# A change to a kernel

A Trainium2 kernel in raw Bass. Each change is traced through the code before it is run; then its result is given, and at the end why.

## The inputs

From the reference program:

~~~python
kernel_name = 'mk_decoder_postln_d2_seqx_r8_0c5b99'
~~~

The reference program's inputs, by name, type and shape:

~~~text
x: float32 [32, 64, 128]
ctx_1024: float32 [32, 64, 128]
L0_attn_Wq: float32 [128, 128]
L0_attn_Wk: float32 [128, 128]
L0_attn_Wv: float32 [128, 128]
L0_attn_Wo: float32 [128, 128]
L0_xattn_Wq: float32 [128, 128]
L0_xattn_Wk: float32 [128, 128]
L0_xattn_Wv: float32 [128, 128]
L0_xattn_Wp: float32 [128, 128]
L0_xattn_bp: float32 [128]
L0_xattn_ln_g: float32 [8]
L0_xattn_ln_b: float32 [8]
L0_ffn_w_gate: float32 [352, 128]
L0_ffn_w_up: float32 [352, 128]
L0_ffn_w_down: float32 [128, 352]
L1_attn_cpe1_w: float32 [128, 1, 3]
L1_attn_cpe1_b: float32 [128]
L1_attn_norm1_g: float32 [128]
L1_attn_norm1_b: float32 [128]
L1_attn_in_w: float32 [128, 128]
L1_attn_in_b: float32 [128]
L1_attn_actp_w: float32 [128, 128]
L1_attn_actp_b: float32 [128]
L1_attn_dwc_w: float32 [128, 1, 3]
L1_attn_dwc_b: float32 [128]
L1_attn_qk_w: float32 [128, 256]
L1_attn_qk_b: float32 [256]
L1_attn_lepe_w: float32 [128, 1, 3]
L1_attn_lepe_b: float32 [128]
L1_attn_out_w: float32 [128, 128]
L1_attn_out_b: float32 [128]
L1_attn_cpe2_w: float32 [128, 1, 3]
L1_attn_cpe2_b: float32 [128]
L1_attn_norm2_g: float32 [128]
L1_attn_norm2_b: float32 [128]
L1_attn_fc1_w: float32 [128, 512]
L1_attn_fc1_b: float32 [512]
L1_attn_fc2_w: float32 [512, 128]
L1_attn_fc2_b: float32 [128]
L1_xattn_Wq: float32 [128, 128]
L1_xattn_bq: float32 [128]
L1_xattn_Wk: float32 [128, 128]
L1_xattn_bk: float32 [128]
L1_xattn_Wv: float32 [128, 128]
L1_xattn_bv: float32 [128]
L1_xattn_Wo: float32 [128, 128]
L1_xattn_bo: float32 [128]
L1_ffn_W_router: float32 [128, 8]
L1_ffn_W_gate: float32 [8, 128, 256]
L1_ffn_b_gate: float32 [8, 256]
L1_ffn_W_up: float32 [8, 128, 256]
L1_ffn_b_up: float32 [8, 256]
L1_ffn_W_out: float32 [8, 256, 128]
L1_ffn_b_out: float32 [8, 128]
~~~

## The kernel

This version passes the check below. Parts that the changes do not touch are left out, as marked.

~~~python
from contextlib import ExitStack
import numpy as np
import concourse.bass as bass
from concourse import mybir
F32 = mybir.dt.float32
BF16 = mybir.dt.bfloat16
I32 = mybir.dt.int32
U32 = mybir.dt.uint32
ALU = mybir.AluOpType
ACT = mybir.ActivationFunctionType
AX = mybir.AxisListType.X
B, S, D = 32, 64, 128
H, DK = 16, 8
P = 128
TILES = 2
TOK = TILES * P
SEQ = TOK // S
XBANK = -(-SEQ * 128 // 512)
CHUNKS = B * S // TOK
GROUPS, GH = 4, 4
PAIRS = H // 2
EPS = 1e-5
FFN, FFN_PAD, BLOCK = 352, 384, 16
KC = FFN_PAD // P
HID = 512
EXPERTS, EM = 8, 256
ABOVE_TIE = float(np.float32(1.0 - 2.0 ** -23))
MAGIC = 1.5 * 2.0 ** 22
COLS = ["x_ln_g", "x_ln_b", "cpe1_b", "n1_g", "n1_b", "in_b", "actp_b", "dwc_b", "q_b", "k_b", "lepe_b",
        "out_b", "cpe2_b", "n2_g", "n2_b", "fc2_b", "bq", "bk", "bv",
        "cpe1_w0", "cpe1_w1", "cpe1_w2", "dwc_w0", "dwc_w1", "dwc_w2", "lepe_w0", "lepe_w1", "lepe_w2",
        "cpe2_w0", "cpe2_w1", "cpe2_w2"]
COL = {n: k for k, n in enumerate(COLS)}
MATS = ["a0_q", "a0_qs", "a0_k", "a0_ks", "a0_v", "a0_o", "a1_q", "a1_k", "a1_v", "a1_o",
        "in", "actp", "q", "k", "out", "a2_q", "a2_k", "a2_v", "a2_o"]
MAT = {n: k for k, n in enumerate(MATS)}
TABLES = [("ident", P), ("rope", P), ("diag", P), ("cos_q", S), ("sin_q", S), ("cos_k", S), ("sin_k", S),
          ("head", H), ("member", GH), ("iota", EXPERTS)]
TAB, _w = {}, 0
for _n, _c in TABLES:
    TAB[_n] = (_w, _w + _c)
    _w += _c
TABLE_W = _w
WINDOW = 12
def spans_of(numbers):
    spans = []
    for n in sorted(numbers):
        if spans and spans[-1].stop == n:
            spans[-1] = range(spans[-1].start, n + 1)
        else:
            spans.append(range(n, n + 1))
    return spans
def tile_phases(parts, last):
    return [0.3 + sum(w for k, w in enumerate(parts) if 0 <= u - k < TILES) for u in range(TILES + last)]
Q = TILES / 4
ATTENTION_TILES = tile_phases([2.6, 0.9, 2.1, 0.3, 0.5], 5)
PHASES = {
# ... lines 58 to 61 left out
    "linear": [w * Q for w in (2.0, 3.0, 1.5, 5.0, 3.5, 2.5, 4.0, 2.0, 2.0, 4.0, 3.0, 1.5, 2.0, 3.5, 2.5, 4.0)],
    "experts": [1.0 * Q, 3.5, 3.5] + [2.6 * Q] * (2 * EXPERTS) + [3.0 * Q],
    "weights": [4.0, 1.0, 4.0],
}
FRONT = PHASES["a0"] + PHASES["a1"] + PHASES["ffn"]
BACK = PHASES["linear"] + PHASES["a2"] + PHASES["experts"]
def weave(front, back):
    at = []
    for half, costs in ((0, front), (1, back)):
        done = 0.0
        for c in costs:
            at.append(((done + c / 2) / sum(costs), half))
            done += c
    return [half for _, half in sorted(at)]
def run(front, back, order):
    halves = (front, back)
    for half in order:
        next(halves[half])
    for h in halves:
        assert next(h, "done") == "done", "a phase is left"
def nothing():
    return
    yield
class Half:
    pass
def decoder(nc, x_in, ctx_in, mats_in, cols_in, fp4_gu_in, fp4_d_in, fc1_in, fc1b_in, fc2_in, bp_in, bo_in,
            router_in, wg_in, wu_in, eb_in, wo_in, bout_in, tables_in, cmask_in, identb_in, out):
    with ExitStack() as ctx:
        def sb(name, shape, dt=F32):
            return ctx.enter_context(nc.sbuf_tensor(name, shape, dt))
        def sem(name):
            return ctx.enter_context(nc.semaphore(name))
        cleared = []
        def signal(name):
            s = sem(name)
            cleared.append(s)
            return s
        mats = sb("mats", [P, len(MATS), P])
        cols = sb("cols", [P, len(COLS)])
        tabs = sb("tabs", [P, TABLE_W])
        cmask = sb("cmask", [P, S], BF16)
        identb = sb("identb", [P, P], BF16)
        fp4_gu = sb("fp4_gu", [P, 2 * KC, P])
        fp4_d = sb("fp4_d", [P, FFN_PAD])
        gu_w = sb("gu_w", [P, 2 * FFN_PAD])
        d_w = sb("d_w", [P, KC, P])
        fc1 = sb("fc1", [P, HID])
        fc1b = sb("fc1b", [P, HID // P])
        fc2 = sb("fc2", [P, HID // P, P])
        bp = sb("bp", [P, P])
        bo = sb("bo", [P, P])
        router = sb("router", [P, EXPERTS])
        wg = sb("wg", [P, EXPERTS, EM])
        wu = sb("wu", [P, EXPERTS, EM])
        eb = sb("eb", [P, 2, EXPERTS * 2])
        wo = sb("wo", [P, EXPERTS * 2, P])
        bout = sb("bout", [EXPERTS, P])
        cw1 = sb("cw1", [P, 2])
        minus_half = sb("minus_half", [P, TILES])
        eps = sb("eps", [P, TILES])
        xin = sb("xin", [P, TILES, P])
        cin = sb("cin", [P, TILES, P])
        xout = sb("xout", [P, TILES, P])
        def half(name, bank):
            h = Half()
            h.bank = bank
            h.x = sb(name + "x", [P, TILES, P])
            h.xT = sb(name + "xT", [P, TOK])
            h.cT = sb(name + "cT", [P, TOK])
            h.resid = sb(name + "resid", [P, TILES, P])
            h.qT = sb(name + "qT", [P, TOK])
            h.kT = sb(name + "kT", [P, TOK])
            h.q4 = sb(name + "q4", [P, GROUPS, TOK])
            h.k4 = sb(name + "k4", [P, SEQ, GH, S])
            h.v2_all = sb(name + "v2", [P, SEQ * H + WINDOW - 2, DK + 1])
            h.v2 = h.v2_all[:, 0:SEQ * H, :].rearrange("p (b h) e -> p b h e", h=H)
            h.probs = sb(name + "probs", [P, 2, H, S])
            h.pT = sb(name + "pT", [P, 2, PAIRS, P])
            h.row_max = sb(name + "row_max", [P, 2, H])
            h.rden = sb(name + "rden", [P, 2, H])
            h.heads = sb(name + "heads", [P, 2, P])
            h.headsT = sb(name + "headsT", [P, 2, P])
            h.r = sb(name + "r", [P, 2, P])
            h.st = sb(name + "st", [P, 2, 6])
            h.mv = sb(name + "mv", [P, 2, 2])
            h.rs = sb(name + "rs", [P, 2])
            h.xt_turned = signal(name + "xt_turned")
            h.xt_here = signal(name + "xt_here")
            h.summed = signal(name + "summed")
            h.stat = signal(name + "stat")
            h.mean_here = signal(name + "mean_here")
            h.eps_added = signal(name + "eps_added")
            h.rstd_here = signal(name + "rstd_here")
            h.x_new = signal(name + "x_new")
            h.resid_here = signal(name + "resid_here")
            h.q_proj = signal(name + "q_proj")
            h.k_proj = signal(name + "k_proj")
            h.v_proj = signal(name + "v_proj")
            h.q_here = signal(name + "q_here")
            h.k_here = signal(name + "k_here")
            h.q4_here = signal(name + "q4_here")
            h.k4_here = signal(name + "k4_here")
            h.v2_here = signal(name + "v2_here")
            h.scores = signal(name + "scores")
            h.max_here = signal(name + "max_here")
            h.shifted = signal(name + "shifted")
            h.exped = signal(name + "exped")
            h.p_turned = signal(name + "p_turned")
            h.pT_here = signal(name + "pT_here")
            h.mixed = signal(name + "mixed")
            h.den_here = signal(name + "den_here")
            h.heads_here = signal(name + "heads_here")
            h.heads_turned = signal(name + "heads_turned")
            h.headsT_here = signal(name + "headsT_here")
            h.projected = signal(name + "projected")
            return h
        F, K = half("f_", 0), half("b_", 4)
        t_cos = sb("t_cos", [P, TOK])
        t_sin = sb("t_sin", [P, TOK])
        qk = sb("qk", [P, 2, TILES * H, DK])
        qk2 = sb("qk2", [P, 2, TILES * H, DK])
        qks = sb("qks", [P, 2 * TILES * H])
        qkv = sb("qkv", [P, 2 * TILES * H])
        qky = sb("qky", [P, 2 * TILES * H])
        qkt = sb("qkt", [P, 2 * TILES * H])
        QW = 2 * KC * P
        qmax = sb("qmax", [P, QW // BLOCK])
        qrcp = sb("qrcp", [P, QW // BLOCK])
        qv = sb("qv", [P, QW])
        qe = sb("qe", [P, QW])
        xq = sb("xq", [P, TILES, P])
        sg = sb("sg", [P, 2, FFN])
        hq = sb("hq", [P, 2, FFN_PAD])
        hT = sb("hT", [P, 2, FFN_PAD])
        a0 = sb("a0", [P, TOK])
        a1 = sb("a1", [P, TOK])
        nt = sb("nt", [P, TILES, P])
        nst = sb("nst", [P, TILES, 6])
        nmv = sb("nmv", [P, TILES, 2])
        nrs = sb("nrs", [P, TILES])
        xn = sb("xn", [P, TOK])
        act_res = sb("act_res", [P, TOK])
        y0 = sb("y0", [P, TOK])
        y1 = sb("y1", [P, TOK])
        xi = sb("xi", [P, TOK])
        e_q = sb("e_q", [P, TOK])
        e_k = sb("e_k", [P, TOK])
        l_q = sb("l_q", [P, TOK])
        l_k = sb("l_k", [P, TOK])
        q_rope = sb("q_rope", [P, TOK])
        k_rope = sb("k_rope", [P, TILES, P])
        vz = sb("vz", [P, TILES, 2, P])
        kvd = sb("kvd", [P, SEQ, P])
        ksum = sb("ksum", [P, SEQ])
        kmd = sb("kmd", [P, SEQ, H])
        zden = sb("zden", [P, TILES * H])
        att = sb("att", [P, TILES, P])
        lep = sb("lep", [P, TOK])
        gel = sb("gel", [P, HID // P, TOK])
        lg = sb("lg", [P, TILES, EXPERTS])
        top = sb("top", [P, TILES, 8])
        topi = sb("topi", [P, TILES, 8], U32)
        topf = sb("topf", [P, TILES, 2])
        small = sb("small", [P, TILES, 4])
        ew = sb("ew", [P, TILES, EXPERTS])
        ew2 = sb("ew2", [P, TILES, EXPERTS])
        ewT = sb("ewT", [EXPERTS, TOK])
        esg = sb("esg", [P, 2, TOK])
        ehid = sb("ehid", [P, 2, 2, TOK])
        acc = sb("acc", [P, TILES, P])
        ps = ctx.enter_context(nc.psum_tensor("ps", [P, 8, 512], F32))
        def col(name):
            return cols[:, COL[name]:COL[name] + 1]
        def mat(name):
            return mats[:, MAT[name], :]
        def tab(name):
            a, b = TAB[name]
            return tabs[:, a:b]
        def seqs(t):
            return t.rearrange("p (b n) -> p b n", n=S)
        def tile(t):
            return slice(P * t, P * t + P)
        ident = tab("ident")
        mats_here = sem("mats_here")
        tabs_here = sem("tabs_here")
        fp4_here = sem("fp4_here")
        biases_here = sem("biases_here")
        late_here = sem("late_here")
# ... lines 250 to 327 left out
        ENGINES = ("pe", "act", "dve", "pool")
        through = {e: signal("through_" + e) for e in ENGINES}
        opened = {e: sem("opened_" + e) for e in ENGINES}
        spans = spans_of([s.num for s in cleared])
        BOTH = weave(FRONT, BACK)
        FIRST = weave(FRONT, PHASES["weights"])
        LAST = weave([], BACK)
        block = ctx.enter_context(nc.Block())
        @block.sync
        def _(sp):
            def tiles(dram, c):
                return dram.rearrange("(c t p) d -> c p t d", t=TILES, p=P)[c]
            def prefetch(c):
                sp.wait_ge(ct_turned, 1)
                sp.sem_clear(c_here)
                sp.dma_start(cin[:, :, :], tiles(ctx_in, c)).then_inc(c_here, 16)
                sp.wait_ge(F.summed, TILES)
                sp.sem_clear(x_here)
                sp.dma_start(xin[:, :, :], tiles(x_in, c)).then_inc(x_here, 16)
            def close_segment():
                for t in through.values():
                    sp.wait_ge(t, 1)
                for span in spans:
                    sp.sem_clear(span)
            def open_segment():
                for t in opened.values():
                    sp.sem_inc(t, 1)
# ... lines 355 to 361 left out
            open_segment()
            sp.dma_start(fp4_gu[:, :, :], fp4_gu_in).then_inc(fp4_here, 16)
            sp.dma_start(fp4_d[:, :], fp4_d_in).then_inc(fp4_here, 16)
            sp.dma_start(bp[:, :], bp_in.partition_broadcast(P)).then_inc(biases_here, 16)
            sp.dma_start(bo[:, :], bo_in.partition_broadcast(P)).then_inc(biases_here, 16)
# ... lines 367 to 369 left out
            for dst, src in late:
                sp.dma_start(dst, src).then_inc(late_here, 16)
            sp.wait_ge(late_here, 16 * len(late))
            sp.wait_ge(xout_free, 16)
            prefetch(1)
# ... lines 375 to 390 left out
        def _(pe):
            def turn_x(h, sub, src, bank):
                for t in range(TILES):
                    if sub:
                        pe.wait_ge(h.x_new, (sub - 1) * TILES + t + 1)
                    ins = pe.transpose(ps[:, bank, tile(t)], src[:, t, :], ident)
                ins.then_inc(h.xt_turned, 1)
            def values(h, src, w, bank):
                for b in range(SEQ):
                    for half in range(2):
                        ins = pe.matmul(ps[S * half:S * half + S, bank + b // 4, tile(b % 4)],
                                        src[:, S * b:S * b + S], mat(w), start=True, stop=True)
                ins.then_inc(h.v_proj, 1)
            def attention_tiles(h, n, sub, causal, w_out):
                B0 = h.bank
                base = n * TILES
                def turn_probs(t, part):
                    pe.wait_ge(h.exped, base + t + 1)
                    if n or t or part:
                        pe.wait_ge(h.pT_here, 2 * (base + t) + part)
                    for j in range(4):
                        ins = pe.transpose(ps[:, B0 + 2, tile(j)],
                                           h.probs[:, t % 2, 8 * part + 2 * j:8 * part + 2 * j + 2, :]
                                           .rearrange("p h k -> p (h k)"), ident)
                    ins.then_inc(h.p_turned, 1)
# ... lines 416 to 429 left out
                for u in range(TILES + 5):
# ... lines 431 to 455 left out
                    if 0 <= u - 2 < TILES:
# ... lines 457 to 462 left out
                        for j in range(PAIRS):
                            for b in range(2):
                                v0 = (2 * t + b) * H + 2 * j
                                ins = pe.matmul(ps[S * b:S * b + S, B0 + 3, 18 * j:18 * j + WINDOW * (DK + 1)],
                                                h.pT[:, t % 2, j, S * b:S * b + S],
                                                h.v2_all[:, v0:v0 + WINDOW, :].rearrange("p h e -> p (h e)"),
                                                start=True, stop=True, skip_group_check=True)
                        ins.then_inc(h.mixed, 1)
                    yield
            def self_attention():
# ... lines 473 to 476 left out
                ins.then_inc(ct_turned, 1)
                turn_x(F, 0, xin, 3)
                yield
                pe.wait_ge(mats_here, 16)
                pe.wait_ge(F.xt_here, 1)
                pe.wait_ge(ct_here, 1)
                pe.matmul(ps[:, 0, 0:TOK], mat("a0_q"), F.xT[:, :], start=True, stop=True)
                pe.matmul(ps[:, 1, 0:TOK], mat("a0_qs"), F.xT[:, :], start=True, stop=True).then_inc(F.q_proj, 1)
                yield
                pe.matmul(ps[:, 2, 0:TOK], mat("a0_k"), F.xT[:, :], start=True, stop=True)
                pe.matmul(ps[:, 3, 0:TOK], mat("a0_ks"), F.xT[:, :], start=True, stop=True).then_inc(F.k_proj, 1)
                yield
                pe.wait_ge(F.q_here, 1)
                values(F, F.xT, "a0_v", 0)
                pe.wait_ge(F.k_here, 1)
                yield
                pe.wait_ge(zeros_set, 1)
                yield from attention_tiles(F, 0, 0, True, "a0_o")
            def cross_attention():
                turn_x(F, 1, F.x, 3)
                yield
                pe.wait_ge(F.xt_here, 2)
                for j, (src, w, sig) in enumerate(((F.xT, "a1_q", F.q_proj), (F.cT, "a1_k", F.k_proj))):
                    for t in range(TILES):
                        ins = pe.matmul(ps[:, j, tile(t)], src[:, tile(t)], mat(w), start=True, stop=True)
                    ins.then_inc(sig, 1)
                values(F, F.cT, "a1_v", 2)
                yield
                yield
                yield
                yield
                pe.wait_ge(hln, 20)
                for j in range(2):
                    for t in range(TILES):
                        ins = pe.transpose(ps[:, j, tile(t)], qk[:, j, H * t:H * t + H, :].rearrange("p h d -> p (h d)"),
                                           ident)
                ins.then_inc(qk_turned, 1)
                yield
                yield from attention_tiles(F, 1, 1, False, "a1_o")
# ... lines 516 to 550 left out
            def ffn_weights():
                yield
                pe.wait_ge(fp4_w_ready, 1)
                for c in range(2 * KC):
                    pe.transpose(ps[:, 4 + c // 4, tile(c % 4)], fp4_gu[:, c, :], ident)
                for c in range(KC):
                    ins = pe.transpose(ps[:, 6, tile(c)], fp4_d[:, tile(c)], ident)
                ins.then_inc(fp4_w_turned, 1)
                yield
                yield
            def turn_tokens(src, bank):
                for t in range(TILES):
                    ins = pe.transpose(ps[:, bank, tile(t)], src[:, tile(t)], ident)
                return ins
            def turn_back(n, bank):
                pe.wait_ge(n_done, n + 1)
                for t in range(TILES):
                    ins = pe.transpose(ps[:, bank, tile(t)], nt[:, t, :], ident)
                ins.then_inc(n_back, 1)
            def linear_block():
# ... lines 571 to 627 left out
                def fc1_part(m):
                    if m >= 2:
                        pe.wait_ge(gelu_here, m - 1)
                    pe.matmul(ps[:, 6 + m % 2, 0:TOK], fc1[:, tile(m)], xn[:, :], start=True, stop=True).then_inc(fc1_done, 1)
                def fc2_part(m):
                    pe.wait_ge(gelu_here, m + 1)
                    return pe.matmul(ps[:, 4, 0:TOK], fc2[:, m, :], gel[:, m, :], start=m == 0, stop=m == HID // P - 1)
                fc1_part(0)
                fc1_part(1)
# ... lines 637 to 642 left out
                fc2_part(2)
                fc2_part(3).then_inc(fc2_done, 1)
                yield
                pe.wait_ge(blk_here, 1)
                for t in range(TILES):
                    ins = pe.transpose(ps[:, 5, tile(t)], y1[:, tile(t)], ident)
                ins.then_inc(K.projected, TILES)
                yield
            def causal_cross_attention():
                turn_x(K, 1, K.x, 7)
                yield
                pe.wait_ge(K.xt_here, 2)
                pe.matmul(ps[:, 4, 0:TOK], mat("a2_q"), K.xT[:, :], start=True, stop=True).then_inc(K.q_proj, 1)
                pe.matmul(ps[:, 5, 0:TOK], mat("a2_k"), K.cT[:, :], start=True, stop=True).then_inc(K.k_proj, 1)
                values(K, K.cT, "a2_v", 6)
                yield
                yield from attention_tiles(K, 0, 1, True, "a2_o")
            def experts():
                turn_x(K, 2, K.x, 7)
                yield
                pe.wait_ge(K.xt_here, 3)
                for t in range(TILES):
                    ins = pe.matmul(ps[:, 6, EXPERTS * t:EXPERTS * t + EXPERTS], K.xT[:, tile(t)], router[:, :],
                                    start=True, stop=True)
                ins.then_inc(logits, 1)
                yield
                yield
                def out_part(e):
                    pe.wait_ge(e_hid, 2 * e + 2)
                    if e:
                        pe.wait_ge(e_acc, TILES * (e + 1))
                    for t in range(TILES):
                        for m in range(2):
                            ins = pe.matmul(ps[:, 6, tile(t)], ehid[:, e % 2, m, tile(t)], wo[:, 2 * e + m, :],
                                            start=m == 0, stop=m == 1)
                    ins.then_inc(e_out, 1)
                for n in range(2 * EXPERTS):
                    if n:
                        pe.wait_ge(e_hid, n)
                    for k, w in enumerate((wg, wu)):
                        ins = pe.matmul(ps[:, 4 + k, 0:TOK], w[:, n // 2, P * (n % 2):P * (n % 2) + P], K.xT[:, :],
                                        start=True, stop=True)
                    ins.then_inc(e_proj, 1)
                    if n == 0:
                        pe.wait_ge(ew_here, 1)
                        for t in range(TILES):
                            ins = pe.transpose(ps[0:EXPERTS, 7, tile(t)], ew[:, t, :], ident)
                        ins.then_inc(ew_turned, 1)
                    if n == 1:
                        pe.wait_ge(ewT_here, 1)
                        for t in range(TILES):
                            ins = pe.matmul(ps[:, 7, tile(t)], ewT[:, tile(t)], bout[:, :], start=True, stop=True)
                        ins.then_inc(bias_mix, 1)
                    if n >= 2 and n % 2 == 0:
                        out_part(n // 2 - 1)
                    yield
                out_part(EXPERTS - 1)
                yield
            def front():
                yield from self_attention()
                yield from cross_attention()
                yield from ffn()
            def back():
                yield from linear_block()
                yield from causal_cross_attention()
                yield from experts()
            def segment(a, b, order):
                pe.wait_ge(opened["pe"], 1)
                pe.sem_clear(opened["pe"])
                run(a, b, order)
                pe.drain().then_inc(through["pe"], 1)
# ... lines 714 to 720 left out
        def _(act):
            def take_x(h, n, bank):
                act.wait_ge(h.xt_turned, n)
                act.activation(h.xT[:, :], ps[:, bank, 0:TOK], ACT.Copy).then_inc(h.xt_here, 1)
            def take_values(h, n, bank):
                act.wait_ge(h.v_proj, n + 1)
                act.wait_ge(zeros_set, 1)
                for half in range(2):
                    rows = slice(S * half, S * half + S)
                    for q in range(XBANK):
                        ins = act.activation(
                            h.v2[rows, 4 * q:4 * q + 4, half::2, 0:DK],
                            ps[rows, bank + q, :].rearrange("p (b j s d) -> p b j s d", b=4, s=2, d=DK)[:, :, :, half, :],
                            ACT.Copy)
                ins.then_inc(h.v2_here, 1)
            def spread_queries(h, n):
                act.wait_ge(h.q_here, n + 1)
                for g in range(GROUPS):
                    rows = slice(32 * g, 32 * g + 32)
                    ins = act.activation(h.q4[rows, g, :], h.qT[rows, :], ACT.Copy)
                ins.then_inc(h.q4_here, 1)
            def spread_keys(h, n):
                act.wait_ge(h.k_here, n + 1)
                for m in range(GH):
                    ins = act.activation(h.k4[:, :, m, :], seqs(h.kT[:, :]), ACT.Copy, scale=tab("member")[:, m:m + 1])
                ins.then_inc(h.k4_here, 1)
            def attention_tiles(h, n, bias=None):
                B0 = h.bank
                base = n * TILES
                def take_probs(t, part):
                    act.wait_ge(h.p_turned, 2 * (base + t) + part + 1)
                    if t >= 2:
                        act.wait_ge(h.mixed, base + t - 1)
                    act.activation(h.pT[:, t % 2, 4 * part:4 * part + 4, :].rearrange("p j q -> p (j q)"), ps[:, B0 + 2, :],
                                   ACT.Copy).then_inc(h.pT_here, 1)
                for u in range(TILES + 5):
                    if 0 <= u - 1 < TILES:
                        take_probs(u - 1, 0)
                    if 0 <= u - 3 < TILES:
                        t = u - 3
                        act.wait_ge(h.heads_turned, base + t + 1)
                        if bias is None:
                            ins = act.activation(h.headsT[:, t % 2, :], ps[:, B0 + 3, 0:P], ACT.Copy)
                        else:
                            ins = act.activation(h.headsT[:, t % 2, :], ps[:, B0 + 3, 0:P], ACT.Identity, bias=bias)
                        ins.then_inc(h.headsT_here, 1)
                    if 0 <= u - 1 < TILES:
                        take_probs(u - 1, 1)
                    if u < TILES:
                        act.wait_ge(h.shifted, base + u + 1)
                        act.activation(h.probs[:, u % 2, :, :], h.probs[:, u % 2, :, :], ACT.Exp).then_inc(h.exped, 1)
                    yield
            def hand_over():
                act.activation(K.x[:, :, :], F.x[:, :, :], ACT.Copy)
                act.activation(K.cT[:, :], F.cT[:, :], ACT.Copy).then_inc(handed, 1)
            def self_attention(with_back):
                if with_back:
                    act.wait_ge(handed, 1)
                act.wait_ge(ct_turned, 1)
                act.activation(F.cT[:, :], ps[:, 0, 0:TOK], ACT.Copy).then_inc(ct_here, 1)
                take_x(F, 1, 3)
                yield
                spread_queries(F, 0)
                yield
                spread_keys(F, 0)
                yield
                take_values(F, 0, 0)
                yield
                yield from attention_tiles(F, 0)
            def cross_attention():
                take_x(F, 2, 3)
                yield
                take_values(F, 1, 2)
                yield
                act.wait_ge(hln, 3)
                act.activation(qk2[:, :, :, :], qk[:, :, :, :], ACT.Square).then_inc(squared, 1)
                yield
                yield
                yield
                act.wait_ge(qk_turned, 1)
                act.activation(F.qT[:, :], ps[:, 0, 0:TOK], ACT.Identity, scale=col("x_ln_g"), bias=col("x_ln_b")).then_inc(F.q_here, 1)
                act.activation(F.kT[:, :], ps[:, 1, 0:TOK], ACT.Identity, scale=col("x_ln_g"), bias=col("x_ln_b")).then_inc(F.k_here, 1)
                spread_queries(F, 1)
                spread_keys(F, 1)
                yield
                yield from attention_tiles(F, 1)
            def ffn():
                yield
                take_x(F, 3, 3)
                yield
                for u in range(TILES + 3):
                    if u < TILES:
                        act.wait_ge(gated, u + 1)
                        if u >= 2:
                            act.wait_ge(hidden, u - 1)
                        act.activation(sg[:, u % 2, :], ps[:, 0, 0:FFN], ACT.Silu).then_inc(silu_here, 1)
                    if 0 <= u - 1 < TILES:
                        t = u - 1
                        act.wait_ge(hq_turned, t + 1)
                        if t >= 2:
                            act.wait_ge(F.projected, 2 * TILES + t - 1)
                        act.activation(hT[:, t % 2, :], ps[:, 2, 0:FFN_PAD], ACT.Copy).then_inc(hT_here, 1)
                    yield
            def ffn_weights():
                yield
                act.wait_ge(fp4_w_turned, 1)
                act.activation(gu_w[:, 0:4 * P], ps[:, 4, :], ACT.Copy)
                act.activation(gu_w[:, 4 * P:6 * P], ps[:, 5, 0:2 * P], ACT.Copy)
                act.activation(d_w[:, :, :], ps[:, 6, 0:KC * P].rearrange("p (c n) -> p c n", n=P),
                               ACT.Copy).then_inc(fp4_w_here, 1)
                yield
                yield
            def linear_block():
# ... lines 834 to 863 left out
                act.wait_ge(roped, 1)
                act.activation(k_rope[:, :, :].rearrange("p t e -> p (t e)"), ps[:, 4, 0:TOK], ACT.Copy).then_inc(rope_here, 1)
                act.wait_ge(roped, 2)
                act.activation(q_rope[:, :], ps[:, 5, 0:TOK], ACT.Copy).then_inc(rope_here, 1)
# ... lines 868 to 876 left out
                act.activation(xn[:, :], ps[:, 5, 0:TOK], ACT.Identity, scale=col("n2_g"), bias=col("n2_b")).then_inc(n_here, 1)
                yield
                for m in range(HID // P):
                    act.wait_ge(fc1_done, m + 1)
                    act.activation(gel[:, m, :], ps[:, 6 + m % 2, 0:TOK], ACT.Gelu, bias=fc1b[:, m:m + 1]).then_inc(gelu_here, 1)
                    if m % 2:
                        yield
                yield
                yield
            def causal_cross_attention():
                take_x(K, 2, 7)
                yield
                take_values(K, 0, 6)
                spread_queries(K, 0)
                spread_keys(K, 0)
                yield
                yield from attention_tiles(K, 0, col("bv"))
            def experts():
                take_x(K, 3, 7)
                yield
                act.wait_ge(rt, 2)
                act.activation(lg[:, :, :], lg[:, :, :], ACT.Exp).then_inc(r_exp, 1)
                yield
                yield
                for n in range(2 * EXPERTS):
                    act.wait_ge(e_proj, n + 1)
                    if n >= 2:
                        act.wait_ge(e_hid, n - 1)
                    act.activation(esg[:, n % 2, :], ps[:, 4, 0:TOK], ACT.Silu, bias=eb[:, 0, n:n + 1]).then_inc(e_silu, 1)
                    if n == 0:
                        act.wait_ge(ew_turned, 1)
                        act.activation(ewT[:, :], ps[0:EXPERTS, 7, 0:TOK], ACT.Copy).then_inc(ewT_here, 1)
                    yield
                yield
            def front(with_back):
                yield from self_attention(with_back)
                yield from cross_attention()
                yield from ffn()
            def back():
                yield from linear_block()
                yield from causal_cross_attention()
                yield from experts()
            def segment(a, b, order, with_back=True):
                act.wait_ge(opened["act"], 1)
                act.sem_clear(opened["act"])
                if with_back:
                    hand_over()
                run(a, b, order)
                act.drain().then_inc(through["act"], 1)
# ... lines 926 to 931 left out
        def _(dve):
            def quantize(src, dst, blocks, sig, count, phase=None):
                n = blocks * BLOCK
                v, e = qv[:, 0:n], qe[:, 0:n]
                v3 = v.rearrange("p (b k) -> p b k", k=BLOCK)
                m, rc = qmax[:, 0:blocks], qrcp[:, 0:blocks]
                def over(t):
                    return t.rearrange("p (b o) -> p b o", o=1).to_broadcast([P, blocks, BLOCK])
# ... lines 940 to 946 left out
                dve.wait_ge(sig, count + 4)
                dve.tensor_scalar(e.bitcast(I32), v.bitcast(I32), 0x7F800000, None, ALU.bitwise_and).then_inc(sig, 1)
                dve.wait_ge(sig, count + 5)
                dve.tensor_scalar(e, e, 1.0, MAGIC, ALU.max, ALU.mult).then_inc(sig, 1)
# ... lines 951 to 956 left out
            def sum_norm(h, sub, t, y, res):
                n = sub * TILES + t + 1
                if n >= 3:
                    dve.wait_ge(h.x_new, n - 2)
                dve.tensor_tensor(h.r[:, t % 2, :], y, res, ALU.add).then_inc(h.summed, 1)
                dve.wait_ge(h.summed, n)
                dve.bn_stats(h.st[:, t % 2, :], h.r[:, t % 2, :]).then_inc(h.stat, 1)
                dve.wait_ge(h.stat, n)
                dve.bn_aggr(h.mv[:, t % 2, :], h.st[:, t % 2, :]).then_inc(h.mean_here, 1)
            def norm_x(h, sub, t, src=None, dst=None):
                dve.wait_ge(h.rstd_here, sub * TILES + t + 1)
                dve.tensor_scalar((h.x if dst is None else dst)[:, t, :], h.r[:, t % 2, :] if src is None else src,
                                  h.mv[:, t % 2, 0:1], h.rs[:, t % 2:t % 2 + 1], ALU.subtract, ALU.mult).then_inc(h.x_new, 1)
            def attention_tiles(h, n, sub, res):
                B0 = h.bank
                base = n * TILES
                for u in range(TILES + 5):
                    if 0 <= u - 4 < TILES:
                        dve.wait_ge(h.projected, sub * TILES + u - 3)
                        if u == 4 and res is h.resid:
                            dve.wait_ge(h.resid_here, 1)
                        sum_norm(h, sub, u - 4, ps[:, B0 + 3, P:2 * P], res[:, u - 4, :])
                    if 0 <= u - 5:
                        norm_x(h, sub, u - 5)
                    if u < TILES:
                        t = u
                        dve.wait_ge(h.scores, base + t + 1)
                        s3 = ps[:, B0:B0 + 2, :].rearrange("p b (h k) -> p (b h) k", k=S)
                        dve.tensor_reduce(h.row_max[:, t % 2, :], s3, AX, ALU.max).then_inc(h.max_here, 1)
                        dve.wait_ge(h.max_here, base + t + 1)
                        if t >= 2:
                            dve.wait_ge(h.p_turned, 2 * (base + t - 2) + 2)
                        dve.tensor_tensor(
                            h.probs[:, t % 2, :, :], s3,
                            h.row_max[:, t % 2, :].rearrange("p (h o) -> p h o", o=1).to_broadcast([P, H, S]),
                            ALU.subtract).then_inc(h.shifted, 1)
                    if 0 <= u - 2 < TILES:
                        t = u - 2
                        dve.wait_ge(h.mixed, base + t + 1)
                        m3 = ps[:, B0 + 3, 0:H * (DK + 1)].rearrange("p (h e) -> p h e", e=DK + 1)
                        inv = h.rden[:, t % 2, :].rearrange("p (h o) -> p h o", o=1)
                        dve.reciprocal(inv, m3[:, :, DK:DK + 1]).then_inc(h.den_here, 1)
                        dve.wait_ge(h.den_here, base + t + 1)
                        dve.tensor_tensor(h.heads[:, t % 2, :].rearrange("p (h d) -> p h d", d=DK), m3[:, :, 0:DK],
                                          inv.to_broadcast([P, H, DK]), ALU.mult).then_inc(h.heads_here, 1)
                    yield
            def rotated(j, sig, dst, here, bank, which):
                dve.wait_ge(sig, 1)
                if j:
                    dve.wait_ge(F.q_here, 1)
                for k, (d, table) in enumerate(((t_cos, "cos_"), (t_sin, "sin_"))):
                    dve.tensor_tensor(seqs(d[:, :]), seqs(ps[:, bank + k, 0:TOK]),
                                      tab(table + which).rearrange("p (o n) -> p o n", o=1).to_broadcast([P, SEQ, S]),
                                      ALU.mult).then_inc(rot, 1)
                dve.wait_ge(rot, 2 * j + 2)
                dve.tensor_tensor(dst[:, :], t_cos[:, :], t_sin[:, :], ALU.add).then_inc(here, 1)
            def self_attention(with_back):
                yield
                rotated(0, F.q_proj, F.qT, F.q_here, 0, "q")
                yield
                rotated(1, F.k_proj, F.kT, F.k_here, 2, "k")
                yield
                yield
                if with_back:
                    dve.wait_ge(handed, 1)
                yield from attention_tiles(F, 0, 0, xin)
            def cross_attention():
                G = 2 * TILES * H
                src = ps[:, 0:2, 0:TOK].rearrange("p j (h d) -> p j h d", d=DK)
                flat = qk[:, :, :, :].rearrange("p j h d -> p (j h) d")
                flat2 = qk2[:, :, :, :].rearrange("p j h d -> p (j h) d")
                def over(t):
                    return t[:, :].rearrange("p (h o) -> p h o", o=1).to_broadcast([P, G, DK])
                def newton(count):
                    dve.wait_ge(hln, count)
                    dve.tensor_tensor(qkt[:, :], qky[:, :], qky[:, :], ALU.mult).then_inc(hln, 1)
                    dve.wait_ge(hln, count + 1)
                    dve.scalar_tensor_tensor(qkt[:, :], qkt[:, :], -0.5, qkv[:, :], ALU.mult, ALU.mult).then_inc(hln, 1)
                    dve.wait_ge(hln, count + 2)
                    dve.scalar_tensor_tensor(qky[:, :], qkt[:, :], 1.5, qky[:, :], ALU.add, ALU.mult).then_inc(hln, 1)
                yield
                dve.wait_ge(F.q_proj, 2)
                dve.wait_ge(F.k_proj, 2)
                dve.tensor_reduce(qks[:, :].rearrange("p (j h) -> p j h", j=2), src, AX, ALU.add).then_inc(hln, 1)
                dve.wait_ge(hln, 1)
                dve.tensor_scalar(qks[:, :], qks[:, :], 1.0 / DK, None, ALU.mult).then_inc(hln, 1)
                yield
                dve.wait_ge(hln, 2)
                dve.tensor_tensor(qk[:, :, :, :], src, qks[:, :].rearrange("p (j h o) -> p j h o", j=2, o=1)
                                  .to_broadcast([P, 2, TILES * H, DK]), ALU.subtract).then_inc(hln, 1)
                dve.wait_ge(squared, 1)
                dve.tensor_reduce(qkv[:, :], flat2, AX, ALU.add).then_inc(hln, 1)
                yield
                dve.wait_ge(hln, 4)
                dve.tensor_scalar(qkv[:, :], qkv[:, :], 1.0 / DK, EPS, ALU.mult, ALU.add).then_inc(hln, 1)
                dve.wait_ge(hln, 5)
                dve.tensor_scalar(qkt[:, :].bitcast(I32), qkv[:, :].bitcast(I32), 1, None, ALU.logical_shift_right).then_inc(hln, 1)
                dve.wait_ge(hln, 6)
                dve.tensor_scalar(qky[:, :].bitcast(I32), qkt[:, :].bitcast(I32), -1.0, float(0x5F3759DF),
                                  ALU.mult, ALU.add).then_inc(hln, 1)
                newton(7)
                newton(10)
                yield
                newton(13)
                newton(16)
                dve.wait_ge(hln, 19)
                dve.tensor_tensor(flat, flat, over(qky), ALU.mult).then_inc(hln, 1)
                yield
                yield
                yield from attention_tiles(F, 1, 1, F.resid)
            def ffn():
# ... lines 1068 to 1073 left out
                for u in range(TILES + 3):
# ... lines 1075 to 1079 left out
                    if u < TILES:
                        t = u
                        dve.wait_ge(silu_here, t + 1)
                        if t >= 2:
                            dve.wait_ge(hq_turned, t - 1)
                        dve.tensor_tensor(hq[:, t % 2, 0:FFN], sg[:, t % 2, :], ps[:, 1, 0:FFN], ALU.mult).then_inc(hidden, 1)
                        dve.wait_ge(hidden, t + 1)
                        if t:
# ... lines 1088 to 1090 left out
                        h3 = hq[:, t % 2, 0:FFN].rearrange("p (b k) -> p b k", k=BLOCK)
                        quantize(h3, h3, FFN // BLOCK, fq, 8 * (t + 1)).then_inc(hq_here, 1)
                    yield
            def ffn_weights():
                dve.wait_ge(fp4_here, 32)
                gu3 = fp4_gu[:, :, :].rearrange("p c (b k) -> p (c b) k", k=BLOCK)
                quantize(gu3, gu3, 2 * KC * P // BLOCK, once, 0).then_inc(once, 1)
                dve.wait_ge(once, 9)
                d3 = fp4_d[:, :].rearrange("p (b k) -> p b k", k=BLOCK)
                quantize(d3, d3, FFN_PAD // BLOCK, once, 9).then_inc(fp4_w_ready, 1)
                dve.wait_ge(fp4_w_ready, 1)
                yield
                yield
                yield
            def taps(n, dst, src, w):
                dve.wait_ge(conv_mid, n + 1)
                dve.scalar_tensor_tensor(seqs(dst)[:, :, 1:S], seqs(src)[:, :, 0:S - 1], col(w + "_w0"),
                                         seqs(dst)[:, :, 1:S], ALU.mult, ALU.add).then_inc(conv_left, 1)
                dve.wait_ge(conv_left, n + 1)
                dve.scalar_tensor_tensor(seqs(dst)[:, :, 0:S - 1], seqs(src)[:, :, 1:S], col(w + "_w2"),
                                         seqs(dst)[:, :, 0:S - 1], ALU.mult, ALU.add).then_inc(conv_done, 1)
# ... lines 1112 to 1125 left out
            def linear_block():
# ... lines 1127 to 1153 left out
                dve.wait_ge(l_den, 1)
                dve.tensor_scalar(zden[:, :], ps[:, 4, 0:TILES * H], 1e-6, None, ALU.add).then_inc(z_here, 1)
                dve.wait_ge(z_here, 1)
                dve.reciprocal(zden[:, :], zden[:, :]).then_inc(z_here, 1)
# ... lines 1158 to 1191 left out
            def causal_cross_attention():
                yield
                dve.wait_ge(K.q_proj, 1)
                dve.tensor_scalar(K.qT[:, :], ps[:, 4, 0:TOK], col("bq"), float(DK) ** -0.5, ALU.add, ALU.mult).then_inc(K.q_here, 1)
                dve.wait_ge(K.k_proj, 1)
                dve.tensor_scalar(K.kT[:, :], ps[:, 5, 0:TOK], col("bk"), None, ALU.add).then_inc(K.k_here, 1)
                yield
                yield from attention_tiles(K, 0, 1, K.resid)
            def experts():
                count = [0]
                def step(ins):
                    count[0] += 1
                    ins.then_inc(rt, 1)
                    dve.wait_ge(rt, count[0])
                def over(t):
                    return t.to_broadcast([P, TILES, EXPERTS])
                def flat(k):
                    return small[:, :, k:k + 1].rearrange("p t o -> p (t o)")
                yield
# ... lines 1211 to 1239 left out
                def add_expert(e):
                    dve.wait_ge(e_out, e + 1)
                    for t in range(TILES):
                        dve.wait_ge(e_acc, TILES * e + t + 1)
                        dve.scalar_tensor_tensor(acc[:, t, :], ps[:, 6, tile(t)], ew[:, t, e:e + 1], acc[:, t, :],
                                                 ALU.mult, ALU.add).then_inc(e_acc, 1)
                for n in range(2 * EXPERTS):
# ... lines 1247 to 1249 left out
                    dve.scalar_tensor_tensor(ehid[:, (n // 2) % 2, n % 2, :], ps[:, 5, 0:TOK], eb[:, 1, n:n + 1],
                                             esg[:, n % 2, :], ALU.add, ALU.mult).then_inc(e_hid, 1)
                    if n == 1:
                        dve.wait_ge(bias_mix, 1)
                        for t in range(TILES):
                            dve.tensor_tensor(acc[:, t, :], ps[:, 7, tile(t)], K.x[:, t, :], ALU.add).then_inc(e_acc, 1)
                    if n >= 2 and n % 2 == 0:
                        add_expert(n // 2 - 1)
# ... lines 1258 to 1260 left out
                for u in range(TILES + 1):
                    if u < TILES:
                        n = 2 * TILES + u + 1
                        dve.wait_ge(e_acc, TILES * EXPERTS + u + 1)
                        dve.wait_ge(K.x_new, n - 2)
                        dve.bn_stats(K.st[:, u % 2, :], acc[:, u, :]).then_inc(K.stat, 1)
                        dve.wait_ge(K.stat, n)
                        dve.bn_aggr(K.mv[:, u % 2, :], K.st[:, u % 2, :]).then_inc(K.mean_here, 1)
# ... lines 1269 to 1271 left out
            def front(with_back):
                yield from self_attention(with_back)
                yield from cross_attention()
                yield from ffn()
            def back():
                yield from linear_block()
                yield from causal_cross_attention()
                yield from experts()
            def segment(a, b, order):
                dve.wait_ge(opened["dve"], 1)
                dve.sem_clear(opened["dve"])
                run(a, b, order)
                dve.drain().then_inc(through["dve"], 1)
# ... lines 1285 to 1294 left out
            dve.tensor_scalar(cw1[:, 0:1], col("cpe1_w1"), 1.0, None, ALU.add)
            dve.tensor_scalar(cw1[:, 1:2], col("cpe2_w1"), 1.0, None, ALU.add).then_inc(zeros_set, 1)
            segment(front(False), ffn_weights(), FIRST)
            with dve.Fori(0, CHUNKS - 1):
# ... lines 1299 to 1302 left out
            def rstd(h, sub, t):
                n = sub * TILES + t + 1
                pool.wait_ge(h.mean_here, n)
                pool.tensor_tensor(h.rs[:, t % 2:t % 2 + 1], h.mv[:, t % 2, 1:2], eps[:, 0:1], ALU.add).then_inc(h.eps_added, 1)
                pool.wait_ge(h.eps_added, n)
                pool.tensor_tensor(h.rs[:, t % 2:t % 2 + 1], h.rs[:, t % 2:t % 2 + 1], minus_half[:, 0:1],
                                   ALU.pow).then_inc(h.rstd_here, 1)
            def block_rstd(n):
                pool.wait_ge(n_mean, n + 1)
                pool.tensor_tensor(nrs[:, :].rearrange("p (t o) -> p t o", o=1), nmv[:, :, 1:2],
                                   eps[:, :].rearrange("p (t o) -> p t o", o=1), ALU.add).then_inc(n_eps, 1)
                pool.wait_ge(n_eps, n + 1)
                pool.tensor_tensor(nrs[:, :], nrs[:, :], minus_half[:, :], ALU.pow).then_inc(n_rstd, 1)
            def residual(h, sub, bias):
                for t in range(TILES):
                    pool.wait_ge(h.x_new, (sub - 1) * TILES + t + 1)
                pool.tensor_tensor(h.resid[:, :, :], h.x[:, :, :],
                                   bias[:, :].rearrange("p (o d) -> p o d", o=1).to_broadcast([P, TILES, P]),
                                   ALU.add).then_inc(h.resid_here, 1)
            def attention_tiles(h, sub):
                for u in range(TILES + 5):
                    if 0 <= u - 4 < TILES:
                        rstd(h, sub, u - 4)
                    yield
# ... lines 1327 to 1357 left out
            def idle():
                for _ in PHASES["weights"]:
                    yield
            def segment(a, b, order):
                pool.wait_ge(opened["pool"], 1)
                pool.sem_clear(opened["pool"])
                run(a, b, order)
                pool.drain().then_inc(through["pool"], 1)
# ... lines 1366 to 1392 left out
    return np.concatenate([t[n].astype(np.float32) for n, _ in TABLES], axis=1), causal, np.eye(P)
def kernel(**inputs):
# ... lines 1395 to 1405 left out
    col = {"x_ln_g": np.tile(a["L0_xattn_ln_g"], H), "x_ln_b": np.tile(a["L0_xattn_ln_b"], H),
# ... lines 1407 to 1414 left out
    def rows(w, chunks):
        return w.reshape(chunks, P, -1).transpose(1, 0, 2)
# ... lines 1417 to 1435 left out
    for name, v in arrays.items():
        v = np.ascontiguousarray(v)
        feed["in_" + name] = v
        aps.append(nc.dram_tensor("in_" + name, v.shape, mybir.dt.from_np(v.dtype), kind="ExternalInput").ap())
    out = nc.dram_tensor("out_x", (B * S, D), F32, kind="ExternalOutput").ap()
# ... lines 1441 to 1444 left out
~~~

## The check

Each version is built for the chip and then run in the instruction-level simulator with its race detector on. The run must end, and the outputs must be finite and agree with the reference within bounds. A version can fail by a data race, a semaphore race, a deadlock, NaN or inf, wrong values, a read of memory that it has not written, or a refusal by the build. The simulator fills memory that was never written with NaN and refuses most reads of bytes that still belong to an earlier tile.

## Change 1, to the kernel above

~~~diff
--- before.py
+++ after.py
@@ -12,7 +12,7 @@
 B, S, D = 32, 64, 128
 H, DK = 16, 8
 P = 128
-TILES = 2
+TILES = 4
 TOK = TILES * P
 SEQ = TOK // S
 XBANK = -(-SEQ * 128 // 512)
@@ -92,6 +92,14 @@
         def sem(name):
             return ctx.enter_context(nc.semaphore(name))
         cleared = []
+        def placed(t, at, *shape):
+            size = int(np.prod(shape))
+            letters = "abc"[:len(t.shape) - 1]
+            flat = t[(slice(None),) * len(t.shape)].rearrange(f"p {' '.join(letters)} -> p ({' '.join(letters)})")
+            assert at + size <= flat.shape[1]
+            names = "uvw"[:len(shape)]
+            return flat[:, at:at + size].rearrange(f"p ({' '.join(names)}) -> p {' '.join(names)}",
+                                                   **dict(zip(names, shape)))
         def signal(name):
             s = sem(name)
             cleared.append(s)
@@ -101,8 +109,6 @@
         tabs = sb("tabs", [P, TABLE_W])
         cmask = sb("cmask", [P, S], BF16)
         identb = sb("identb", [P, P], BF16)
-        fp4_gu = sb("fp4_gu", [P, 2 * KC, P])
-        fp4_d = sb("fp4_d", [P, FFN_PAD])
         gu_w = sb("gu_w", [P, 2 * FFN_PAD])
         d_w = sb("d_w", [P, KC, P])
         fc1 = sb("fc1", [P, HID])
@@ -176,10 +182,12 @@
             h.projected = signal(name + "projected")
             return h
         F, K = half("f_", 0), half("b_", 4)
-        t_cos = sb("t_cos", [P, TOK])
-        t_sin = sb("t_sin", [P, TOK])
-        qk = sb("qk", [P, 2, TILES * H, DK])
-        qk2 = sb("qk2", [P, 2, TILES * H, DK])
+        fp4_gu = placed(K.k4, 0, 2 * KC, P)
+        fp4_d = placed(K.k4, 2 * KC * P, FFN_PAD)
+        t_cos = placed(F.pT, 0, TOK)
+        t_sin = placed(F.pT, TOK, TOK)
+        qk = placed(F.probs, 0, 2, TILES * H, DK)
+        qk2 = placed(F.probs, 2 * TOK, 2, TILES * H, DK)
         qks = sb("qks", [P, 2 * TILES * H])
         qkv = sb("qkv", [P, 2 * TILES * H])
         qky = sb("qky", [P, 2 * TILES * H])
@@ -190,9 +198,9 @@
         qv = sb("qv", [P, QW])
         qe = sb("qe", [P, QW])
         xq = sb("xq", [P, TILES, P])
-        sg = sb("sg", [P, 2, FFN])
+        sg = placed(F.k4, 0, 2, FFN)
         hq = sb("hq", [P, 2, FFN_PAD])
-        hT = sb("hT", [P, 2, FFN_PAD])
+        hT = placed(F.k4, 2 * FFN, 2, FFN_PAD)
         a0 = sb("a0", [P, TOK])
         a1 = sb("a1", [P, TOK])
         nt = sb("nt", [P, TILES, P])
@@ -209,15 +217,15 @@
         l_q = sb("l_q", [P, TOK])
         l_k = sb("l_k", [P, TOK])
         q_rope = sb("q_rope", [P, TOK])
-        k_rope = sb("k_rope", [P, TILES, P])
+        k_rope = placed(K.pT, 2 * TOK, TILES, P)
         vz = sb("vz", [P, TILES, 2, P])
-        kvd = sb("kvd", [P, SEQ, P])
+        kvd = placed(K.pT, 0, SEQ, P)
         ksum = sb("ksum", [P, SEQ])
         kmd = sb("kmd", [P, SEQ, H])
         zden = sb("zden", [P, TILES * H])
-        att = sb("att", [P, TILES, P])
+        att = placed(K.pT, 3 * TOK, TILES, P)
         lep = sb("lep", [P, TOK])
-        gel = sb("gel", [P, HID // P, TOK])
+        gel = placed(K.probs, 0, HID // P, TOK)
         lg = sb("lg", [P, TILES, EXPERTS])
         top = sb("top", [P, TILES, 8])
         topi = sb("topi", [P, TILES, 8], U32)
@@ -225,10 +233,10 @@
         small = sb("small", [P, TILES, 4])
         ew = sb("ew", [P, TILES, EXPERTS])
         ew2 = sb("ew2", [P, TILES, EXPERTS])
-        ewT = sb("ewT", [EXPERTS, TOK])
-        esg = sb("esg", [P, 2, TOK])
-        ehid = sb("ehid", [P, 2, 2, TOK])
-        acc = sb("acc", [P, TILES, P])
+        ewT = placed(K.k4, 3 * TOK, TOK)[0:EXPERTS, :]
+        esg = placed(K.k4, 0, 2, TOK)
+        ehid = placed(K.pT, 0, 2, 2, TOK)
+        acc = placed(K.k4, 2 * TOK, TILES, P)
         ps = ctx.enter_context(nc.psum_tensor("ps", [P, 8, 512], F32))
         def col(name):
             return cols[:, COL[name]:COL[name] + 1]
~~~

### Trace

1. The diff, hunk by hunk.
 - `TILES` 2 → 4. Then TOK = 512, SEQ = 8, XBANK = ceil(1024/512) = 2, CHUNKS = 2048/512 = 4, Q = 1.
 - New helper `placed`: a flat view of an existing tensor, from an offset.
 - `fp4_gu`, `fp4_d` go to K.k4; `t_cos`, `t_sin` to F.pT; `qk`, `qk2` to F.probs.
 - `sg`, `hT` go to F.k4; `k_rope`, `kvd`, `att` to K.pT; `gel` to K.probs.
 - `ewT`, `esg`, `acc` go to K.k4; `ehid` to K.pT. No semaphore is added or removed.

2. Extents. F/K k4 = 8·4·64 = 2048 floats per partition, probs = 2·16·64 = 2048, pT = 2·8·128 = 2048.
 - fp4 pair: 768 + 384 = 1152. t_cos/t_sin: 0..512..1024. qk 0..1024, qk2 1024..2048. sg 0..704, hT 704..1472.
 - kvd 0..1024, k_rope 1024..1536, att 1536..2048. gel 2048. esg 0..1024, acc 1024..1536, ewT 1536..2048. ehid 2048.
 All satisfy `assert at + size <= flat.shape[1]`. The parents have three free dims, so "abc" suffices, and shapes have at most three, so "uvw" suffices.

3. Is there SBUF space? In floats per partition:
 - Constants and io, mats through xout: 13521.
 - One half: six 512 buffers 3072, q4 + k4 4096, v2 138·9 = 1242, probs + pT 4096, row_max/rden 64, heads/headsT/r 768, statistics 18: 13356; two halves 26712.
 - Remaining unplaced buffers, qks through ew2: 12036.
 Sum 52269 floats = 209076 bytes. The Trainium skill's SBUF page gives about 208 KiB usable: about 3,800 bytes remain. Rounding some thirty small tensors costs well under that. The printed allocations fit.

4. PSUM widths. `ps[:, 0, 0:TOK]` is 512 fp32, exactly one 2 KiB bank, and a matmul moves at most 512 columns. `values` writes `bank + b // 4`, so b = 0..3 in the first bank and 4..7 in the second: banks 0,1 (self), 2,3 (cross), 6,7 (causal). `take_values` loops q = 0, 1 over the same banks.
 Bank 1 in self attention was read by `rotated(0, ...)`; `pe.wait_ge(F.q_here, 1)` closes that. Banks 3 and 7 held the transposed x; `pe.wait_ge(F.xt_here, 2)` and `pe.wait_ge(K.xt_here, 2)` close those.
 The last v2 window: v0 = 7·16 + 14 = 126, end 138 = SEQ·H + 10. It fits.

5. Can t_cos/t_sin collide with pT? DVE writes and reads them in `rotated`; the second round waits `F.q_here`. ACT's first `take_probs` comes after `spread_keys`, which waits `F.k_here` ≥ 1, raised by the last add that reads them. The previous chunk's PE reads of pT precede PE's drain into `through`, which sync collects before reopening. Closed.

6. Can qk/qk2 collide with probs? The self-attention probabilities are last read by PE `turn_probs`. DVE's first qk write follows `dve.wait_ge(F.q_proj, 2)`, raised by a later matmul; the TensorE page says matmuls complete in program order. ACT's Square into qk2 waits hln ≥ 3, after that write.
 Afterwards, DVE writes probs slot 0 (exactly qk's bytes) only after `h.scores`, which PE raises after the qk transposes. ACT's read of qk is closed by `squared` ≥ 1. The reduction of qk2 is closed by `dve.wait_ge(hln, 4)` before slot 1 is written.

7. sg and hT over F.k4: k4's readers are the score matmuls. sg is written after `act.wait_ge(gated, u + 1)`, a later PE signal; hT after `hq_turned`. With four tiles the guards go live: u = 2 waits hidden ≥ 1 and u = 3 hidden ≥ 2; hT at t = 2 waits projected ≥ 2·4 + 1 = 9. Each frees the slot being rewritten. `hq`, whose padding columns must persist, stays separate.

8. fp4 weights over K.k4: the sync queue loads them once, and only `ffn_weights` in the first segment uses them. The back half is absent there (`segment(front(False), ffn_weights(), FIRST)`). DVE waits `fp4_here` ≥ 32, PE reads them before its drain, and K.k4's first `spread_keys` is in a later segment. `spread_keys` then writes every k4 element, so no initial contents are needed.

9. Linear-block placements. gel is read by PE fc2; DVE writes K.probs only after later scores. ACT writes K.pT after `p_turned`, later than PE work on kvd, k_rope and att. The att writer, the kvd formation over 1024 columns and whether any constant zeros are needed there lie in omitted `linear_block` lines and are not guessed at.

10. Experts. K.k4's score reads precede `e_proj` on PE, and esg waits `e_proj`; ewT waits `ew_turned`; acc waits `bias_mix`. ehid over K.pT: the mix matmuls read pT earlier on PE, and esg, an input of the ehid write, is produced after e_proj. The exact DVE wait is omitted. esg, acc and ewT do not overlap one another. Final acc reads precede DVE's drain, so the next chunk's spread is ordered.

11. Attention with four tiles, run by hand. DVE t = 2 writes probs slot 0 after p_turned ≥ 2; ACT t = 2 writes pT slot 0 after mixed ≥ 1; t = 3 after p_turned ≥ 4 and mixed ≥ 2. `sum_norm` at t = 2 in sub 0 has n = 3 and waits x_new ≥ 1, produced by `norm_x(0)` at u = 5, one trip earlier. No cycle appears.
 The new meeting is the mix of tile 2 (u = 4), columns 0..234 of bank B0+3, with projection 0 in columns 128..256 read by DVE. At two tiles, mixing ended before projection began. The PE waits ahead of the mix are partly omitted. DVE's order (sum_norm first at u = 4, then the mixed read) accommodates such a wait without deadlock.

12. Phase counts: `tile_phases` yields TILES + 5 = 9, matching the loops. Experts: 3 + 16 + 1 = 20 costs and 20 PE yields. `prefetch` waits `F.summed` ≥ TILES before rewriting xin. Generic counts scale.

13. Nothing printed fails. The riskiest new access is qk2/qk inside F.probs, closed by `dve.wait_ge(F.q_proj, 2)` and the later `h.scores` wait. Residual doubt lies in the omitted linear-block and PE mix lines and the modest space margin. The forecast is that the version passes.

Verdict before the run: it passes the check (chance of passing: 80 in 100).

### Result

The version failed with a data race.

~~~text
PsumBankConflict: PSUM bank conflict (core 0): DVE READ(ps) and the earlier PE WRITE(ps) both use PSUM bank 3, partitions 0-31, and nothing orders them: the earlier instruction is PE instruction #174 and engine DVE is only synchronized with PE instructions through #172.
Prior Instruction I-380 :  PE Matmult wait:S[f_x_new]>=2 out=[dt.float32@ps_set+1664:[[4096, 128], [1, 128]]] in=[dt.float32@tabs_set:[[668, 128], [1, 128]], dt.float32@f_x_set+128:[[512, 128], [1, 128]]] start_tensor_calc=True stop_tensor_calc=True is_transpose=True tile_size=(128, 128) tile_position=(0, 0) 
Current Instruction I-2826 : DVE TensorTensor wait:S[f_x_new]>=2 out=[dt.float32@f_r_set+128:[[256, 128], [1, 128]]] in=[dt.float32@ps_set+1664:[[4096, 128], [1, 128]], dt.float32@xin_set+384:[[512, 128], [1, 128]]] op=AluOpType.add  update:S[f_summed]++1
~~~

## Trying a fix

The message pairs two uses of PSUM bank 3. Offset 1664 is 3·512 + 128. The earlier PE transpose reads `f_x_set+128`: it is t = 1 of `turn_x(F, 1, F.x, 3)`, allowed by `x_new` ≥ 2. The current DVE add reads `xin_set+384`: `sum_norm` for tile 3, reading its projection. It too waits for `x_new` ≥ 2. Nothing makes the transpose wait for that read, and it overwrites the same columns. With `TILES = 2`, `norm_x(0)` followed the last `sum_norm`; `TILES = 4` ended that. All projections of a sublayer must be read before the first transpose of x writes their bank. Waiting for `x_new` ≥ `sub * TILES` ahead of the loop supplies it. The same helper serves `turn_x(K, 2, K.x, 7)`, whose bank 7 has the same slip.

~~~diff
--- before.py
+++ after.py
@@ -399,7 +399,7 @@
         def _(pe):
             def turn_x(h, sub, src, bank):
-                for t in range(TILES):
-                    if sub:
-                        pe.wait_ge(h.x_new, (sub - 1) * TILES + t + 1)
+                if sub:
+                    pe.wait_ge(h.x_new, sub * TILES)
+                for t in range(TILES):
                     ins = pe.transpose(ps[:, bank, tile(t)], src[:, t, :], ident)
                 ins.then_inc(h.xt_turned, 1)
~~~

The last `norm_x` waits on `rstd_here`, which follows its tile's `summed`, so the wait covers all four DVE reads of projections in the bank. The last transpose already waited for this very count, so moving it forward adds no dependency cycle, semaphore or space. The attention loop had reached tile 3 without an earlier report. What can still fail is what the first fault hid, among it the four-tile feed-forward, linear-block and expert phases, whose waits are partly left out. Chance of passing: 77 in 100.

The patched version passed the check.

The pass confirms the conflict in bank 3 and shows no second fault; the patched version was not run on a chip. The patch cures the fault: the projections are read before any transpose writes their bank. It gives up the overlap of early transposes with the last sums and norms, also for `turn_x(K, 1, K.x, 7)`, whose block's transposed output sits in bank 5. Bank 7's share was not tested alone.

## Why change 1 failed

A bank may be rewritten once its last reader is done; an early tile's `x_new` does not show that. With two tiles, `x_new` 1 came after both sums. With four, norm(1) precedes sum(3). The rule comes from the message; the Trainium skill's PSUM page says that a TensorE write and a VectorE read in one bank and quadrant at the same time raise an error, and that the read mostly returns wrong data. The projection itself may also be overwritten.

The trace in hindsight. Step 4 stopped short: it closed banks 3 and 7 with "`pe.wait_ge(F.xt_here, 2)` and `pe.wait_ge(K.xt_here, 2)` close those". Those waits order what comes after the transposes. Nothing was asked about who still reads bank 3 when `turn_x(F, 1, F.x, 3)` begins to write it.

Step 11 held the needed numbers: it noted that `sum_norm` at t = 2 waits x_new ≥ 1, produced one trip earlier, but used them to look for a cycle and then called the mix against the projection "The new meeting", as if it were the only one. Listing DVE's trips u = 4 to 8 beside the waits of `turn_x`, `(sub - 1) * TILES + t + 1`, would have shown which sums were still to come.

Step 13 then gave "Nothing printed fails" and named the placement in F.probs as the riskiest access, although the fault comes from the constant `TILES`, not from any placement. The patched version passed with every placement kept.

To carry over. When a tile count grows in a software-pipelined kernel, recheck each reuse of a PSUM bank whose guard is an early tile's signal: does that signal still follow the last tile's read of the bank?
